# A change to a kernel

A Trainium2 kernel in raw Bass. Each change is traced through the code before it is run; then its result is given, and at the end why.

## The inputs

From the reference program:

~~~python
kernel_name = 'mk_xattn_ffn_d2_seqx_r8_6b52ad'
~~~

The reference program's inputs, by name, type and shape:

~~~text
x: float32 [8, 128, 512]
ctx_4096: float32 [8, 128, 512]
L0_xattn_Wt: float32 [128, 128]
L0_xattn_Wp: float32 [128, 128]
L0_xattn_Wg: float32 [128, 128]
L0_xattn_Wz: float32 [128, 16]
L0_xattn_gn_w: float32 [128]
L0_xattn_gn_b: float32 [128]
L0_ffn_weight_q: float32 [512, 512]
L0_ffn_fp8_scales: float32 [2048]
L0_ffn_bias: float32 [512]
L1_xattn_Wq: float32 [1536, 512]
L1_xattn_Wk: float32 [384, 512]
L1_xattn_Wv: float32 [384, 512]
L1_xattn_Wo: float32 [512, 1536]
L1_ffn_kernel: float32 [512, 512]
L1_ffn_bias: float32 [512]
~~~

## The kernel

This version passes the check below. Parts that the changes do not touch are left out, as marked.

~~~python
# ... lines 1 to 4 stand in the diff
F32R = mybir.dt.float32r
BF16 = mybir.dt.bfloat16
ALU = mybir.AluOpType
ACT = mybir.ActivationFunctionType
AX = mybir.AxisListType
P = 128
B = 8
D = 512
KC = D // P
GROUPS = 8
GROUP = P // GROUPS
H, KV, HD = 16, 4, 96
G = H // KV
HQ, HKV = H * HD, KV * HD
S = 2 * P
EPS = 1e-5
SCALE = HD ** -0.5
BOUND8, BOUND16 = 127.0, 32767.0
# ... lines 23 to 37 stand in the diff
def wait_apart(eng, sem, count, passed):
    eng.wait_ge(sem, count)
    eng.sem_inc(passed, 1)
class Steps:
    def __init__(self, eng, sem, b, per):
        self.eng, self.sem, self.b, self.per, self.k = eng, sem, b, per, 0
    def done(self, ins):
        self.k += 1
        ins.then_inc(self.sem, 1)
    def settle(self):
        self.eng.wait_ge(self.sem, self.k if self.per is None else upto(self.b, self.per, self.k))
# ... lines 49 to 52 left out
def products(nc, out, pairs):
    last = None
    n = len(pairs)
    for i, ((lh, ll), (rh, rl)) in enumerate(pairs):
        nc.tensor.matmul(out, lh, rh, start=(i == 0), stop=False)
        nc.tensor.matmul(out, lh, rl, start=False, stop=False)
        last = nc.tensor.matmul(out, ll, rh, start=False, stop=(i == n - 1))
    return last
# ... lines 61 to 88 stand in the diff
        def sem(name):
            return sem_in(name, stack)
        group_ones = sb("group_ones", [P, P])
        l0_sb = sb("l0_sb", [P, 3, P])
        wz_blocks = sb("wz_blocks", [P, P])
        wzt_sb = sb("wzt_sb", [P, P])
# ... lines 95 to 105 stand in the diff
        gn_in = sb("gn_in", [P, PASSES, 2, PASS])
        att_mu = sb("att_mu", [P, PASSES, 2, PASS])
        dev, gvar = sb("dev", [P, B]), sb("gvar", [P, B])
        gn_s, gn_t = sb("gn_s", [P, B]), sb("gn_t", [P, B])
        minus_half = sb("minus_half", [P, PASS])
        small = sb("small", [P, 16])
        const_in, l0_in, wz_in, gn_in_dma = sem("const_in"), sem("l0_in"), sem("wz_in"), sem("gn_in_dma")
# ... lines 113 to 122 stand in the diff
        p_mm, p_out, g_mm, weighed, z_mm, z_out = (
            sem("p_mm"), sem("p_out"), sem("g_mm"), sem("weighed"), sem("z_mm"), sem("z_out"))
        gn_ready, gn_mm, dev_ready, dev_mm, gvar_ready, gn_rstd, gn_done = (
            sem("gn_ready"), sem("gn_mm"), sem("dev_ready"), sem("dev_mm"), sem("gvar_ready"), sem("gn_rstd"),
            sem("gn_done"))
        y_out = sem("y_out")
        ln1_mv, ln1_rstd, ln1_done, bias_done = sem("ln1_mv"), sem("ln1_rstd"), sem("ln1_done"), sem("bias_done")
        ln_t_mm, ln_t_out, ffn_mm, x2_done = sem("ln_t_mm"), sem("ln_t_out"), sem("ffn_mm"), sem("x2_done")
# ... lines 131 to 133 left out
        c_rows = ctx.rearrange("b c d -> (b c) d")
        k_raw = cs[:, 0:KC, :]
        k_max, k_diag, k_ones = cs[:, 4, :], cs[:, 5:7, :], cs[:, 7, 0:P]
        def group(i):
# ... lines 138 to 148 stand in the diff
                def rows_in(dst, src, i, arrived):
                    for b in group(i):
                        sp.dma_start(dst[:, b, :], src[b * P:(b + 1) * P, :]).then_inc(arrived[b], 16)
                rows_in(xs, x_rows, 0, x_in)
                sp.dma_start(l0_sb[:], l0_w.rearrange("w k o -> k w o")).then_inc(l0_in, 16)
                sp.wait_ge(zeroed, 1)
                for g in range(GROUPS):
                    at = slice(g * GROUP, (g + 1) * GROUP)
                    sp.dma_start(wz_blocks[at, at], wz_t[g]).then_inc(wz_in, 16)
# ... lines 158 to 160 left out
                sp.dma_start(gn_w[:], gn[0]).then_inc(gn_in_dma, 16)
                sp.dma_start(gn_b[:], gn[1]).then_inc(gn_in_dma, 16)
                sp.dma_start(ident[:], consts[:, 0:P]).then_inc(const_in, 16)
                sp.dma_start(group_ones[:], consts[:, P:2 * P]).then_inc(const_in, 16)
                sp.dma_start(ffn_sb[:], ffn_w.rearrange("(k p) n -> p k n", p=P)).then_inc(ffn_in, 16)
# ... lines 166 to 183 stand in the diff
                nc.gpsimd.memset(minus_half[:], -0.5).then_inc(pool_step, 1)
                roots = [0]
                def inverse_root(dst, src, i, sem_out):
                    at = slice(i * PASS, (i + 1) * PASS)
                    roots[0] += 1
                    nc.gpsimd.tensor_scalar(var_eps[:, at], src, EPS, None, ALU.add).then_inc(pool_step, 1)
                    pool.wait_ge(pool_step, 1 + roots[0])
                    nc.gpsimd.tensor_tensor(dst[:, at], var_eps[:, at], minus_half[:], ALU.pow).then_inc(sem_out, 1)
# ... lines 192 to 203 left out
                def biases(i):
                    for b in group(i):
                        pool.wait_ge(ln1_done, b + 1)
                        nc.gpsimd.tensor_tensor(xs[:, b, :], xs[:, b, :], ffn_bias_sb[:], ALU.add)\
                            .then_inc(bias_done, 1)
                def units(first, last):
# ... lines 210 to 238 stand in the diff
                        nc.scalar.copy(t[:, b, :], psum[:, b % PASS, :]).then_inc(p_out, 1)
                def z_copy(i):
                    for b in group(i):
                        act.wait_ge(z_mm, b + 1)
                        act.wait_ge(weighed, b + 1)
                        nc.scalar.copy(t[:, b, :], psum[:, b % PASS, :]).then_inc(z_out, 1)
# ... lines 245 to 249 left out
                def ln_t_copy(first, last):
                    for b in range(first, last):
# ... lines 252 to 258 stand in the diff
                p_copy(0)
# ... lines 260 to 283 stand in the diff
                def columns(i):
                    return slice(i * PASS, (i + 1) * PASS)
                def moments(i, src, waits):
                    for b in group(i):
                        waits(b)
                        ins = nc.vector.bn_stats(stats[:, b, :], src[:, b, :])
                    s.done(ins)
                    s.settle()
                def aggregate(i, sem_out):
                    for b in group(i):
                        ins = nc.vector.bn_aggr(mv[:, b, :], stats[:, b, :])
# ... lines 295 to 299 left out
                def normalise(i, sem_in_, sem_out):
                    v.wait_ge(sem_in_, i + 1)
                    for b in group(i):
                        nc.vector.tensor_scalar(t[:, b, :], xs[:, b, :], mv[:, b, 0:1], rstd[:, b:b + 1],
                                                ALU.subtract, ALU.mult).then_inc(sem_out, 1)
                def weigh(first, last):
                    for b in range(first, last):
                        v.wait_ge(p_out, b + 1)
                        v.wait_ge(g_mm, b + 1)
                        bank = psum[:, PASS + b % PASS, :]
                        nc.vector.tensor_tensor_reduce(
# ... lines 311 to 320 stand in the diff
                    s.done(nc.vector.tensor_copy(att_mu[:, i, 0, :], psum[:, GN_BANK, 0:PASS]))
                    s.done(nc.vector.tensor_scalar(att_mu[:, i, 1, :], psum[:, GN_BANK, PASS:2 * PASS],
                                                   1.0 / GROUP, None, ALU.mult))
# ... lines 324 to 329 left out
                    nc.vector.tensor_tensor(dev[:, at], gvar[:, at], mv[:, at, 1], ALU.add).then_inc(dev_ready, 1)
# ... lines 331 to 335 left out
                def group_affine(i):
# ... lines 337 to 348 left out
                def first_sum(i):
                    v.wait_ge(sum_done, (i + 1) * PASS)
                    for b in group(i):
                        v.wait_ge(y_out, b + 1)
                        s.done(nc.vector.tensor_tensor(xs[:, b, :], xs[:, b, :], t[:, b, :], ALU.add))
                    moments(i, xs, lambda b: s.settle())
                    aggregate(i, ln1_mv)
                def second_sum(first, last):
                    for b in range(first, last):
                        v.wait_ge(bias_done, b + 1)
                        v.wait_ge(ffn_mm, b + 1)
                        nc.vector.tensor_tensor(xs[:, b, :], psum[:, PASS + b % PASS, :], xs[:, b, :], ALU.add)\
                            .then_inc(x2_done, 1)
                def units(first, last):
                    for u in range(first, last):
                        if unit_on_dve(u):
                            unit_low(v, nc.vector, u)
# ... lines 366 to 374 left out
                def kernel_maxima():
                    v.wait_ge(kernel_in, 16)
                    nc.vector.tensor_reduce(k_max, k_raw.rearrange("p k n -> p n k"), AX.X, ALU.max,
                                            apply_absolute_value=True).then_inc(kmax_ready, 1)
                def kernel_scales():
# ... lines 380 to 392 left out
                    for n in range(2):
                        for j in range(KC):
                            at = 4 + 4 * n + j
                            ins = nc.vector.tensor_scalar(k_diag[:, n, j * P:(j + 1) * P], ident[:],
                                                          small[:, at:at + 1], None, ALU.mult)
                    ins.then_inc(diag_ready, 1)
                def kernel_quantised():
# ... lines 400 to 408 left out
                    s.done(nc.vector.tensor_scalar(kernel_q[:], k_raw, MAGIC, None, ALU.subtract))
                for i in range(PASSES):
                    moments(i, xs, lambda b: v.wait_ge(x_in[b], 16))
# ... lines 412 to 443 stand in the diff
                def context_weights():
                    pe.wait_ge(l0_in, 16)
# ... lines 446 to 448 left out
                def p_and_g(first, last):
                    for b in range(first, last):
                        pe.wait_ge(ln0_done, b + 1)
                        if b >= PASS:
                            pe.wait_ge(z_out, b + 1 - PASS)
# ... lines 454 to 469 left out
                def group_sums(i):
                    pe.wait_ge(gn_ready, i + 1)
                    if i == 0:
                        pe.wait_ge(const_in, 32)
                    pe.wait_ge(weighed, (i + 1) * PASS)
                    nc.tensor.matmul(psum[:, GN_BANK, 0:2 * PASS], group_ones[:],
                                     gn_in[:, i].rearrange("p a b -> p (a b)"), start=True, stop=True)\
                        .then_inc(gn_mm, 1)
                def deviation_sums(i):
                    pe.wait_ge(dev_ready, i + 1)
                    nc.tensor.matmul(psum[:, GN_BANK, 2 * PASS:3 * PASS], group_ones[:],
                                     dev[:, i * PASS:(i + 1) * PASS], start=True, stop=True).then_inc(dev_mm, 1)
# ... lines 482 to 500 stand in the diff
                        ins = nc.tensor.transpose(psum[:, KMAX_BANK, k * P:(k + 1) * P],
                                                  k_max[:, k * P:(k + 1) * P], ident[:])
                    ins.then_inc(kmax_t, 1)
                def kernel_spread():
                    pe.wait_ge(diag_ready, 1)
                    for n in range(2):
                        nc.tensor.matmul(psum[:, (KSCALE_BANK, KMAX_BANK)[n], :], k_ones, k_diag[:, n, :],
                                         start=True, stop=True).then_inc(spread, 1)
# ... lines 509 to 512 left out
                group_sums(0)
                p_and_g(6, 7)
# ... lines 515 to 533 stand in the diff
    s.settle()
    s.done(nc.vector.tensor_scalar(one[0], one[0], 1.0 / bound, None, ALU.mult))
    s.settle()
    s.done(nc.vector.scalar_tensor_tensor(one[1], one[0], 0.0, one[0], ALU.is_equal, ALU.add))
# ... lines 538 to 545 stand in the diff
        def sem(name):
            return sem_in(name, stack)
# ... lines 548 to 556 stand in the diff
        xq_t = sb("xq_t", [P, KC, P], BF16)
        q_t = sb("q_t", [HD, 2, H, P], F32R)
        k_t = sb("k_t", [HD, 2, KV, S], F32R)
# ... lines 560 to 568 left out
        stats = sb("stats2", [P, 2, 6])
        mv = sb("mv2", [P, 2, 2])
        rstd = sb("rstd2", [P, 2])
# ... lines 572 to 583 stand in the diff
        s_mm, max_done, exp_done, inv_done, scaled = (
            sem("s_mm"), sem("max_done"), sem("exp_done"), sem("inv_done"), sem("scaled"))
# ... lines 586 to 592 left out
        PT_BANK = [4, 5]
        PV_BANK, WO_BANK = 6, 7
        LAT_BANK = 7
        Q_BANK = [2, 3, 0]
        QT_BANK = [4, 5, 1, 6]
        KT_BANK = [7, 5]
# ... lines 599 to 602 left out
        with nc.Block() as block:
            @block.sync
            def _(sp):
                def load_next(n, row):
                    sp.dma_start(x2_next[:], x2_dram[bass.ds(row, P), :]).then_inc(x2n_in, 16)
                    sp.dma_start(ctx_raw[:], ctx_t[bass.ds(n, 1), :, :].rearrange("b (k p) t -> p (b k) t", p=P))\
                        .then_inc(ctx_in, 16)
# ... lines 610 to 618 left out
                def batch(b, last, f):
# ... lines 620 to 626 left out
                    if f is not None:
                        sp.wait_ge(lat_mm, b + 2)
                        sp.wait_ge(ctx_lo, b + 2)
                        load_next(f, following)
                    if last is not None:
                        store(last, before)
# ... lines 633 to 639 stand in the diff
                batch(0, None, 2)
                with sp.Fori(1, B - 2) as b:
                    batch(b, b - 1, b + 2)
                for b in range(B - 2, B):
                    batch(b, b - 1, None)
# ... lines 645 to 652 stand in the diff
                    pool.wait_ge(sem_eps, b + 1)
                    nc.gpsimd.tensor_tensor(rstd[:, place:place + 1], var_eps[:, place:place + 1], minus_half[:],
                                            ALU.pow).then_inc(sem_out, 1)
                def latent_root(n):
                    wait_apart(pool, lat_step, upto(n, 3, 2), pool_passed)
                    inverse_root(n, 0, lat_eps, lat_rstd)
                def ctx_low(n):
                    pool.wait_ge(ctx_hi, n + 1)
                    nc.gpsimd.tensor_tensor(hid[:, LO, :, 0:P], ctx_raw[:], hid[:, HI, :, 0:P].bitcast(F32),
                                            ALU.subtract).then_inc(ctx_lo, 1)
# ... lines 663 to 668 left out
                def quantise_out(b):
# ... lines 670 to 679 left out
                    nc.gpsimd.tensor_tensor(x2_cur[:], work[:], x2_cur[:], ALU.add).then_inc(out_done, 1)
                def project(b, f):
                    if f is not None:
                        latent_root(f)
                    if b is not None:
                        dense_root(b)
                        dense_biased(b)
                    if f is not None:
# ... lines 688 to 696 stand in the diff
                dense_root(B - 1)
            @block.scalar
            def _(act):
                def ctx_high(n):
                    if not isinstance(n, int) or n >= 1:
                        act.wait_ge(v_mm, upto(n, 2, 0))
                    act.wait_ge(ctx_in, upto(n, 16, 16))
                    nc.scalar.copy(hid[:, HI, :, 0:P], ctx_raw[:]).then_inc(ctx_hi, 1)
                def lat_high(n):
                    act.wait_ge(lat_mm, n + 1)
                    nc.scalar.copy(hid[:, HI, :, P:S], psum[:, LAT_BANK, :].rearrange("p (k t) -> p k t", k=KC))\
                        .then_inc(lat_hi, 1)
# ... lines 709 to 711 left out
                def exps(b, g):
# ... lines 713 to 715 left out
                    for h in range(G):
                        ins = nc.scalar.activation(
# ... lines 718 to 767 left out
                def project(n, b, f):
                    qt_high(n, 1)
                    q_copy(n, 2)
                    v_high(n, 0)
                    qt_high(n, 2)
                    qt_high(n, 3)
                    if b is not None:
                        quantised(b)
                    exps(n, 0)
                    exps(n, 1)
                    kt_high(n, 1)
                    v_high(n, 1)
# ... lines 780 to 789 stand in the diff
                with act.Fori(0, B - 2) as b:
                    heads(b, b + 1)
                    project(b + 1, b, b + 2)
                heads(B - 2, B - 1)
                project(B - 1, B - 2, None)
                heads(B - 1, None)
                quantised(B - 1)
# ... lines 797 to 803 stand in the diff
                def lat_normal(n):
                    v.wait_ge(lat_rstd, n + 1)
                    nc.vector.tensor_scalar(x2_next[:], x2_next[:], mv[:, 0, 0:1], rstd[:, 0:1], ALU.subtract,
                                            ALU.mult).then_inc(lat_step, 1)
                def low(dst, src, high, sem_out):
                    nc.vector.tensor_tensor(dst, src, high.bitcast(F32), ALU.subtract).then_inc(sem_out, 1)
                def lat_low(n):
                    v.wait_ge(lat_hi, n + 1)
                    low(hid[:, LO, :, P:S], psum[:, LAT_BANK, :].rearrange("p (k t) -> p k t", k=KC),
                        hid[:, HI, :, P:S], lat_lo)
# ... lines 814 to 820 left out
                def scale_probs(b, g):
# ... lines 822 to 824 left out
                    for h in range(G):
                        at = probs[:, g % 2, h * S:(h + 1) * S]
                        ins = nc.vector.tensor_scalar(at, at, rinv[:, g % 2, h:h + 1], None, ALU.mult)
# ... lines 828 to 890 left out
                def project(n, b, f):
# ... lines 892 to 908 left out
                        scale_out(b, s)
# ... lines 910 to 918 stand in the diff
                    heads(b, b + 1)
                    project(b + 1, b, b + 2)
# ... lines 921 to 929 left out
                last = Steps(v, tail_step, 0, None)
# ... lines 931 to 938 left out
            def _(pe):
                def lat_transpose(n, b):
                    pe.wait_ge(lat_step, upto(n, 3, 3))
                    if b is not None:
                        pe.wait_ge(c_step, upto(b, C_STEPS, SCALED_STEP))
                    for k in range(KC):
                        ins = nc.tensor.transpose(psum[:, LAT_BANK, k * P:(k + 1) * P],
                                                  x2_next[:, k * P:(k + 1) * P], ident[:])
                    ins.then_inc(lat_mm, 1)
# ... lines 948 to 959 left out
                def keys(n, j):
# ... lines 961 to 965 left out
                    for h in range(2):
                        ins = products(nc, psum[0:HD, KT_BANK[j], h * S:(h + 1) * S], [
# ... lines 968 to 1012 left out
                def merge(b, g):
                    for c in range(3):
# ... lines 1015 to 1017 left out
                        first, last = g == 0 and c == 0, g == KV - 1 and c == 2
                        nc.tensor.matmul(psum[:, WO_BANK, :], oh, wh, start=first, stop=False)
                        nc.tensor.matmul(psum[:, WO_BANK, :], oh, wl, start=False, stop=False)
                        ins = nc.tensor.matmul(psum[:, WO_BANK, :], ol, wh, start=False, stop=last)
# ... lines 1022 to 1046 left out
                def dense_transpose(b):
                    pe.wait_ge(xq_done, b + 1)
                    for k in range(KC):
                        ins = nc.tensor.transpose(psum[:, WO_BANK, :].bitcast(BF16)[:, k * P:(k + 1) * P],
                                                  xq[:, k * P:(k + 1) * P], ident16[:])
                    ins.then_inc(xqt_mm, 1)
                def dense(b):
                    pe.wait_ge(xqt_out, b + 1)
                    for k in range(KC):
                        ins = nc.tensor.matmul(psum[:, WO_BANK, :], xq_t[:, k, :], kernel_q[:, k, :], start=(k == 0),
                                               stop=(k == KC - 1))
                    ins.then_inc(y_mm, 1)
# ... lines 1059 to 1064 stand in the diff
                    if b is not None:
                        merge(b, 2)
# ... lines 1067 to 1076 left out
                        dense(b)
                    keys(n, 1)
# ... lines 1079 to 1085 stand in the diff
                query_transpose(0, 0, None)
                project(0, None, 1)
# ... lines 1088 to 1097 left out
def kernel(x, ctx_4096, L0_xattn_Wt, L0_xattn_Wp, L0_xattn_Wg, L0_xattn_Wz, L0_xattn_gn_w, L0_xattn_gn_b,
# ... lines 1099 to 1103 left out
    def chunks(w):
        return np.asarray(w).reshape(-1, P, w.shape[1])
    c = np.ascontiguousarray
    wq, wk, wv = (np.asarray(w).T for w in (L1_xattn_Wq, L1_xattn_Wk, L1_xattn_Wv))
# ... lines 1108 to 1114 stand in the diff
        "ctx": c(ctx_4096),
        "ctx_t": c(np.asarray(ctx_4096).transpose(0, 2, 1)),
        "consts": np.concatenate([np.eye(P), groups[:, None] == groups[None, :]], axis=1).astype(np.float32),
# ... lines 1118 to 1134 left out
~~~

## The check

Each version is built for the chip and then run in the instruction-level simulator with its race detector on. The run must end, and the outputs must be finite and agree with the reference within bounds. A version can fail by a data race, a semaphore race, a deadlock, NaN or inf, wrong values, a read of memory that it has not written, or a refusal by the build. The simulator fills memory that was never written with NaN and refuses most reads of bytes that still belong to an earlier tile.

## Change 1, to the kernel above

~~~diff
--- before.py
+++ after.py
@@ -1,4 +1,5 @@
 from contextlib import ExitStack
+from types import SimpleNamespace
 import concourse.bass as bass
 from concourse import mybir
 F32 = mybir.dt.float32
@@ -23,15 +24,17 @@
 MAGIC = 1.5 * 2.0 ** 23
 PASS = 4
 PASSES = B // PASS
-Q_COL = 0
+O_COL = 0
+Q_COL = O_COL + HQ // P * D
 KV_COL = Q_COL + KC * HQ
-O_COL = KV_COL + KC * 2 * HKV
-W_COLS = O_COL + HQ // P * D
+W_COLS = KV_COL + KC * 2 * HKV
 UNIT = 1024
 UNITS = W_COLS // UNIT
-KERNEL_AFTER = 9
+O_UNITS = Q_COL // UNIT
+KERNEL_AFTER = 12
 GN_BANK = 7
 KMAX_BANK, KSCALE_BANK = 2, 3
+LAT1_BANK = 3
 HI, LO = 0, 1
 def upto(b, per, k):
     return b * per + k
@@ -61,28 +64,44 @@
 def build(nc, x, ctx, ctx_t, consts, l0_w, wz_t, gn, ffn_w, ffn_scales, ffn_bias, weights,
           kernel_w, kernel_bias, out):
     with ExitStack() as stack:
-        def sb(name, shape, dt, where=stack):
+        def sb(name, shape, dt=F32, where=stack):
             return where.enter_context(nc.sbuf_tensor(name, shape, dt))
         def sem(name, where=stack):
             return where.enter_context(nc.semaphore(name))
         x2_dram = nc.dram_tensor("x2_scratch", [B * P, D], F32, kind="Internal").ap()
-        with ExitStack() as raw:
-            w_raw = sb("w_raw", [P, W_COLS], F32, raw)
+        with ExitStack() as early:
+            w_raw = sb("w_raw", [P, W_COLS], F32, early)
         w_lo = sb("w_lo", [P, W_COLS], F32R)
-        w_split = [sb("w_hi", [P, W_COLS], F32R), w_lo]
+        with ExitStack() as early:
+            ffn_hi = sb("ffn_hi", [P, KC, D], F32R, early)
+            with ExitStack() as earliest:
+                scales_sb = sb("scales_sb", [P, KC, D], F32, earliest)
+            ffn_lo = sb("ffn_lo", [P, KC, D], F32R, early)
+            ln_t = sb("ln_t", [P, 2, 2, KC, P], F32R, early)
+        w_hi = sb("w_hi", [P, W_COLS], F32R)
+        w_split = [w_hi, w_lo]
+        hid = sb("hid", [P, 2, KC, S], F32R)
+        ctx_raw = sb("ctx_raw", [P, KC, P])
+        x2_next = sb("x2_next", [P, D])
         ident = sb("ident", [P, P], F32)
         ident16 = sb("ident16", [P, P], BF16)
         kernel_q = sb("kernel_q", [P, KC, D], BF16)
         kernel_scale = sb("kernel_scale", [P, D], F32)
         bias_q = sb("bias_q", [P, D], F32)
         psum = stack.enter_context(nc.psum_tensor("psum", [P, 8, D], F32))
-        phase1(nc, sb, sem, psum, x, ctx, consts, l0_w, wz_t, gn, ffn_w, ffn_scales, ffn_bias, weights,
-               kernel_w, kernel_bias, x2_dram, w_raw, w_split, ident, ident16, kernel_q, kernel_scale, bias_q)
-        phase2(nc, sb, sem, psum, ctx_t, x2_dram, out, w_split, ident, ident16, kernel_q, kernel_scale,
-               bias_q)
-def phase1(nc, sb_in, sem_in, psum, x, ctx, consts, l0_w, wz_t, gn, ffn_w, ffn_scales, ffn_bias,
-           weights, kernel_w, kernel_bias, x2_dram, w_raw, w_split, ident, ident16, kernel_q, kernel_scale,
-           bias_q):
+        both = SimpleNamespace(
+            w_raw=w_raw, w_split=w_split, ident=ident, ident16=ident16, kernel_q=kernel_q,
+            kernel_scale=kernel_scale, bias_q=bias_q, hid=hid, ctx_raw=ctx_raw, x2_next=x2_next,
+            x2_stored=sem("x2_stored"), wo_in=sem("wo_in"), ctx_in=sem("ctx_in"), ctx_hi=sem("ctx_hi"),
+            ctx_lo=sem("ctx_lo"), lat_step=sem("lat_step"), lat_eps=sem("lat_eps"), lat_rstd=sem("lat_rstd"),
+            lat_mm=sem("lat_mm"), lat_hi=sem("lat_hi"), lat_lo=sem("lat_lo"))
+        phase1(nc, sb, sem, psum, x, ctx, ctx_t, consts, l0_w, wz_t, gn, ffn_w, ffn_scales, ffn_bias, weights,
+               kernel_w, kernel_bias, x2_dram, both, ffn_hi, ffn_lo, scales_sb, ln_t)
+        phase2(nc, sb, sem, psum, ctx_t, x2_dram, out, both)
+def phase1(nc, sb_in, sem_in, psum, x, ctx, ctx_t, consts, l0_w, wz_t, gn, ffn_w, ffn_scales, ffn_bias,
+           weights, kernel_w, kernel_bias, x2_dram, both, ffn_hi, ffn_lo, scales_sb, ln_t):
+    w_raw, w_split, ident, ident16 = both.w_raw, both.w_split, both.ident, both.ident16
+    kernel_q, kernel_scale, bias_q = both.kernel_q, both.kernel_scale, both.bias_q
     with ExitStack() as stack:
         def sb(name, shape, dt=F32):
             return sb_in(name, shape, dt, stack)
@@ -95,11 +114,9 @@
         gn_w, gn_b = sb("gn_w", [P, 1]), sb("gn_b", [P, 1])
         ffn_sb = sb("ffn_sb", [P, KC, D])
         ffn_bias_sb = sb("ffn_bias_sb", [P, D])
-        scales_sb = sb("scales_sb", [P, KC, D])
         xs = sb("xs", [P, B, D])
         cs = sb("cs", [P, B, D])
         t = sb("t", [P, B, D])
-        ln_t = sb("ln_t", [P, 2, KC, P])
         stats = sb("stats", [P, B, 6])
         mv = sb("mv", [P, B, 2])
         var_eps, rstd = sb("var_eps", [P, B]), sb("rstd", [P, B])
@@ -113,10 +130,10 @@
         ffn_in, fbias_in, kernel_in, kbias_in = sem("ffn_in"), sem("fbias_in"), sem("kernel_in"), sem("kbias_in")
         x_in = [sem(f"x_in{b}") for b in range(B)]
         c_in = [sem(f"c_in{b}") for b in range(B)]
-        unit_in = [sem(f"unit_in{u}") for u in range(UNITS)]
-        x2_stored = sem("x2_stored")
+        unit_in = [sem(f"unit_in{u}") for u in range(O_UNITS, UNITS)]
         zeroed, ident16_made = sem("zeroed"), sem("ident16_made")
         wzt_mm, wzt_out, ffn_scaled = sem("wzt_mm"), sem("wzt_out"), sem("ffn_scaled")
+        ffn_high, ffn_low, ln_t_lo = sem("ffn_high"), sem("ffn_low"), sem("ln_t_lo")
         unit_hi, unit_lo = sem("unit_hi"), [sem("unit_lo_pool"), sem("unit_lo_dve")]
         step, pool_step = sem("dve_step"), sem("pool_step")
         ln0_mv, ln0_rstd, ln0_done, sum_done = sem("ln0_mv"), sem("ln0_rstd"), sem("ln0_done"), sem("sum_done")
@@ -138,11 +155,13 @@
             return range(i * PASS, (i + 1) * PASS)
         def unit_on_dve(u):
             return int(u % 3 == 2)
+        def unit(u):
+            cols = slice((O_UNITS + u) * UNIT, (O_UNITS + u + 1) * UNIT)
+            return w_raw[:, cols], w_split[HI][:, cols], w_split[LO][:, cols]
         def unit_low(eng, e, u):
             eng.wait_ge(unit_hi, u + 1)
-            low, raw, high = (w[:, u * UNIT:(u + 1) * UNIT] for w in (w_split[LO], w_raw, w_split[HI]))
-            e.tensor_tensor(low, raw, high.bitcast(F32), ALU.subtract)\
-                .then_inc(unit_lo[unit_on_dve(u)], 1)
+            raw, high, low = unit(u)
+            e.tensor_tensor(low, raw, high.bitcast(F32), ALU.subtract).then_inc(unit_lo[unit_on_dve(u)], 1)
         with nc.Block() as block:
             @block.sync
             def _(sp):
@@ -166,18 +185,20 @@
                 sp.dma_start(scales_sb[:].rearrange("p k n -> p (k n)"),
                              ffn_scales.rearrange("k n -> (k n)").partition_broadcast(P)).then_inc(ffn_in, 16)
                 sp.dma_start(ffn_bias_sb[:], ffn_bias.partition_broadcast(P)).then_inc(fbias_in, 16)
-                for u in range(UNITS):
+                sp.dma_start(both.ctx_raw[:],
+                             ctx_t[0].rearrange("(k p) t -> p k t", p=P)).then_inc(both.ctx_in, 16)
+                for u in range(O_UNITS, UNITS):
                     cols = slice(u * UNIT, (u + 1) * UNIT)
                     if u == KERNEL_AFTER:
                         sp.dma_start(bias_q[:], kernel_bias.partition_broadcast(P)).then_inc(kbias_in, 16)
                         sp.wait_ge(sum_done, B)
                         sp.wait_ge(z_mm, B)
                         sp.dma_start(k_raw, kernel_w.rearrange("(k p) n -> p k n", p=P)).then_inc(kernel_in, 16)
-                    sp.dma_start(w_raw[:, cols], weights[:, cols]).then_inc(unit_in[u], 16)
+                    sp.dma_start(w_raw[:, cols], weights[:, cols]).then_inc(unit_in[u - O_UNITS], 16)
+                sp.dma_start(w_raw[:, 0:Q_COL], weights[:, 0:Q_COL]).then_inc(both.wo_in, 16)
                 for b in range(B):
                     sp.wait_ge(x2_done, b + 1)
-                    sp.dma_start(x2_dram[b * P:(b + 1) * P, :], xs[:, b, :]).then_inc(x2_stored, 16)
-                sp.wait_ge(x2_stored, 16 * B)
+                    sp.dma_start(x2_dram[b * P:(b + 1) * P, :], xs[:, b, :]).then_inc(both.x2_stored, 16)
             @block.gpsimd
             def _(pool):
                 nc.gpsimd.memset(wz_blocks[:], 0.0).then_inc(zeroed, 1)
@@ -210,29 +231,58 @@
                     for u in range(first, last):
                         if not unit_on_dve(u):
                             unit_low(pool, nc.gpsimd, u)
+                def dense_low(first, last):
+                    for k in range(first, last):
+                        if k == 0:
+                            pool.wait_ge(ffn_scaled, KC)
+                        pool.wait_ge(ffn_high, k + 1)
+                        nc.gpsimd.tensor_tensor(ffn_lo[:, k], ffn_sb[:, k], ffn_hi[:, k].bitcast(F32),
+                                                ALU.subtract).then_inc(ffn_low, 1)
+                def context_low():
+                    pool.wait_ge(both.ctx_hi, 1)
+                    nc.gpsimd.tensor_tensor(both.hid[:, LO, :, 0:P], both.ctx_raw[:],
+                                            both.hid[:, HI, :, 0:P].bitcast(F32), ALU.subtract)\
+                        .then_inc(both.ctx_lo, 1)
+                def latent_root():
+                    pool.wait_ge(both.lat_step, 2)
+                    nc.gpsimd.tensor_scalar(var_eps[:, 0:1], mv[:, 0, 1:2], EPS, None, ALU.add)\
+                        .then_inc(both.lat_eps, 1)
+                    pool.wait_ge(both.lat_eps, 1)
+                    nc.gpsimd.tensor_tensor(rstd[:, 0:1], var_eps[:, 0:1], minus_half[:, 0:1], ALU.pow)\
+                        .then_inc(both.lat_rstd, 1)
                 ln_root(0, ln0_mv, ln0_rstd)
                 sums(0)
                 ln_root(1, ln0_mv, ln0_rstd)
                 sums(1)
                 gn_root(0)
                 pool.wait_ge(ffn_in, 32)
-                nc.gpsimd.tensor_tensor(ffn_sb[:], ffn_sb[:], scales_sb[:], ALU.mult).then_inc(ffn_scaled, 1)
-                units(0, 1)
+                for k in range(KC):
+                    nc.gpsimd.tensor_tensor(ffn_sb[:, k], ffn_sb[:, k], scales_sb[:, k], ALU.mult)\
+                        .then_inc(ffn_scaled, 1)
+                dense_low(0, 2)
                 ln_root(0, ln1_mv, ln1_rstd)
+                dense_low(2, 4)
                 gn_root(1)
                 pool.wait_ge(fbias_in, 16)
                 biases(0)
-                units(1, 2)
                 ln_root(1, ln1_mv, ln1_rstd)
                 biases(1)
-                units(2, UNITS)
+                units(0, 3)
+                context_low()
+                units(3, 6)
+                latent_root()
+                units(6, UNITS - O_UNITS)
             @block.scalar
             def _(act):
                 def units(first, last):
                     for u in range(first, last):
                         act.wait_ge(unit_in[u], 16)
-                        cols = slice(u * UNIT, (u + 1) * UNIT)
-                        nc.scalar.copy(w_split[HI][:, cols], w_raw[:, cols]).then_inc(unit_hi, 1)
+                        raw, high, _ = unit(u)
+                        nc.scalar.copy(high, raw).then_inc(unit_hi, 1)
+                def dense_high(first, last):
+                    for k in range(first, last):
+                        act.wait_ge(ffn_scaled, k + 1)
+                        nc.scalar.copy(ffn_hi[:, k], ffn_sb[:, k]).then_inc(ffn_high, 1)
                 def p_copy(i):
                     for b in group(i):
                         act.wait_ge(p_mm, b + 1)
@@ -252,7 +302,7 @@
                         act.wait_ge(ln_t_mm, b + 1)
                         if b >= 2:
                             act.wait_ge(ffn_mm, b - 1)
-                        nc.scalar.copy(ln_t[:, b % 2], psum[:, b % 2, :].rearrange("p (k t) -> p k t", k=KC))\
+                        nc.scalar.copy(ln_t[:, b % 2, HI], psum[:, b % 2, :].rearrange("p (k t) -> p k t", k=KC))\
                             .then_inc(ln_t_out, 1)
                 act.wait_ge(wzt_mm, 1)
                 nc.scalar.copy(wzt_sb[:], psum[:, 7, 0:P]).then_inc(wzt_out, 1)
@@ -260,24 +310,30 @@
                 z_copy(0)
                 p_copy(1)
                 y_normal(0)
+                dense_high(0, 1)
                 z_copy(1)
+                dense_high(1, 4)
                 act.wait_ge(const_in, 32)
                 nc.scalar.copy(ident16[:], ident[:]).then_inc(ident16_made, 1)
-                units(0, 2)
+                units(0, 1)
+                ln_t_copy(0, 2)
+                units(1, 2)
+                ln_t_copy(2, 3)
                 y_normal(1)
-                ln_t_copy(0, 2)
+                ln_t_copy(3, 4)
+                act.wait_ge(both.ctx_in, 16)
+                nc.scalar.copy(both.hid[:, HI, :, 0:P], both.ctx_raw[:]).then_inc(both.ctx_hi, 1)
                 units(2, 4)
-                ln_t_copy(2, 3)
+                ln_t_copy(4, 5)
                 units(4, 6)
-                ln_t_copy(3, 4)
+                ln_t_copy(5, 6)
                 units(6, 8)
-                ln_t_copy(4, 5)
-                units(8, 10)
-                ln_t_copy(5, 6)
-                units(10, 12)
                 ln_t_copy(6, 7)
-                units(12, UNITS)
+                units(8, UNITS - O_UNITS)
                 ln_t_copy(7, 8)
+                act.wait_ge(both.lat_mm, 1)
+                nc.scalar.copy(both.hid[:, HI, :, P:S], psum[:, LAT1_BANK, :].rearrange("p (k t) -> p k t", k=KC))\
+                    .then_inc(both.lat_hi, 1)
             @block.vector
             def _(v):
                 s = Steps(v, step, 0, None)
@@ -311,10 +367,35 @@
                             out=bank, in0=bank, in1=t[:, b, :], scale=1.0, scalar=0.0,
                             op0=ALU.mult, op1=ALU.add, accum_out=gn_in[:, b // PASS, 0, b % PASS:b % PASS + 1])\
                             .then_inc(weighed, 1)
-                def z_moments(i):
-                    moments(i, t, lambda b: v.wait_ge(z_out, b + 1))
+                def z_stats(first, last):
+                    for b in range(first, last):
+                        v.wait_ge(z_out, b + 1)
+                        s.done(nc.vector.bn_stats(stats[:, b, :], t[:, b, :]))
+                def z_means(i):
+                    s.settle()
                     aggregate(i, None)
                     nc.vector.tensor_copy(gn_in[:, i, 1, :], mv[:, columns(i), 0]).then_inc(gn_ready, 1)
+                def ln_t_low(first, last):
+                    for b in range(first, last):
+                        v.wait_ge(ln_t_out, b + 1)
+                        nc.vector.tensor_tensor(
+                            ln_t[:, b % 2, LO], psum[:, b % 2, :].rearrange("p (k t) -> p k t", k=KC),
+                            ln_t[:, b % 2, HI].bitcast(F32), ALU.subtract).then_inc(ln_t_lo, 1)
+                def latent_moments():
+                    v.wait_ge(x2_done, 1)
+                    nc.vector.bn_stats(stats[:, 0, :], xs[:, 0, :]).then_inc(both.lat_step, 1)
+                    v.wait_ge(both.lat_step, 1)
+                    nc.vector.bn_aggr(mv[:, 0, :], stats[:, 0, :]).then_inc(both.lat_step, 1)
+                def latent_normal():
+                    v.wait_ge(both.lat_rstd, 1)
+                    nc.vector.tensor_scalar(both.x2_next[:], xs[:, 0, :], mv[:, 0, 0:1], rstd[:, 0:1],
+                                            ALU.subtract, ALU.mult).then_inc(both.lat_step, 1)
+                def latent_low():
+                    v.wait_ge(both.lat_hi, 1)
+                    nc.vector.tensor_tensor(both.hid[:, LO, :, P:S],
+                                            psum[:, LAT1_BANK, :].rearrange("p (k t) -> p k t", k=KC),
+                                            both.hid[:, HI, :, P:S].bitcast(F32), ALU.subtract)\
+                        .then_inc(both.lat_lo, 1)
                 def group_mean(i):
                     at = columns(i)
                     v.wait_ge(gn_mm, i + 1)
@@ -412,32 +493,44 @@
                     aggregate(i, ln0_mv)
                     normalise(i, ln0_rstd, ln0_done)
                 weigh(0, 4)
-                z_moments(0)
+                z_stats(0, 4)
+                z_means(0)
                 group_mean(0)
                 group_variance(0)
                 weigh(4, 6)
                 group_affine(0)
                 weigh(6, 8)
                 first_sum(0)
-                z_moments(1)
+                z_stats(4, 6)
                 normalise(0, ln1_rstd, ln1_done)
+                z_stats(6, 8)
+                z_means(1)
+                ln_t_low(0, 2)
                 group_mean(1)
+                ln_t_low(2, 3)
                 group_variance(1)
+                group_affine(1)
+                ln_t_low(3, 4)
+                first_sum(1)
+                second_sum(0, 1)
+                normalise(1, ln1_rstd, ln1_done)
+                kernel_maxima()
+                ln_t_low(4, 5)
+                second_sum(1, 4)
+                kernel_scales()
+                ln_t_low(5, 6)
+                latent_moments()
+                units(0, 6)
+                kernel_quantised()
+                second_sum(4, 5)
+                ln_t_low(6, 7)
+                second_sum(5, 6)
+                latent_normal()
+                ln_t_low(7, 8)
+                units(6, UNITS - O_UNITS)
                 kernel_bias_quantised()
-                group_affine(1)
-                units(0, 3)
-                first_sum(1)
-                kernel_maxima()
-                normalise(1, ln1_rstd, ln1_done)
-                second_sum(0, 2)
-                units(3, 6)
-                kernel_scales()
-                second_sum(2, 3)
-                kernel_quantised()
-                second_sum(3, 6)
-                units(6, 12)
                 second_sum(6, 7)
-                units(12, UNITS)
+                latent_low()
                 second_sum(7, 8)
             @block.tensor
             def _(pe):
@@ -482,19 +575,32 @@
                 def transpose(b):
                     pe.wait_ge(ln1_done, b + 1)
                     if b >= 2:
-                        pe.wait_ge(ln_t_out, b - 1)
+                        pe.wait_ge(ln_t_lo, b - 1)
                     for k in range(KC):
                         ins = nc.tensor.transpose(psum[:, b % 2, k * P:(k + 1) * P],
                                                   t[:, b, k * P:(k + 1) * P], ident[:])
                     ins.then_inc(ln_t_mm, 1)
                 def ffn(b):
-                    pe.wait_ge(ln_t_out, b + 1)
+                    pe.wait_ge(ln_t_lo, b + 1)
                     if b >= PASS:
                         pe.wait_ge(x2_done, b + 1 - PASS)
+                    else:
+                        pe.wait_ge(gvar_ready, 1)
+                    bank = psum[:, PASS + b % PASS, :]
                     for k in range(KC):
-                        ins = nc.tensor.matmul(psum[:, PASS + b % PASS, :], ln_t[:, b % 2, k, :], ffn_sb[:, k, :],
-                                               start=(k == 0), stop=(k == KC - 1))
+                        if b == 0:
+                            pe.wait_ge(ffn_low, k + 1)
+                        high, low = (ln_t[:, b % 2, part, k, :] for part in (HI, LO))
+                        nc.tensor.matmul(bank, high, ffn_hi[:, k, :], start=(k == 0), stop=False)
+                        nc.tensor.matmul(bank, high, ffn_lo[:, k, :], start=False, stop=False)
+                        ins = nc.tensor.matmul(bank, low, ffn_hi[:, k, :], start=False, stop=(k == KC - 1))
                     ins.then_inc(ffn_mm, 1)
+                def latent_transpose():
+                    pe.wait_ge(both.lat_step, 3)
+                    for k in range(KC):
+                        ins = nc.tensor.transpose(psum[:, LAT1_BANK, k * P:(k + 1) * P],
+                                                  both.x2_next[:, k * P:(k + 1) * P], ident[:])
+                    ins.then_inc(both.lat_mm, 1)
                 def kernel_maxima_rows():
                     pe.wait_ge(kmax_ready, 1)
                     for k in range(KC):
@@ -515,19 +621,27 @@
                 deviation_sums(0)
                 p_and_g(7, 8)
                 z(1)
-                group_sums(1)
-                deviation_sums(1)
                 transpose(0)
                 transpose(1)
-                pe.wait_ge(ffn_scaled, 1)
-                for b in range(B):
-                    if b == 2:
-                        kernel_maxima_rows()
-                    elif b == 4:
-                        kernel_spread()
-                    ffn(b)
-                    if b + 2 < B:
-                        transpose(b + 2)
+                ffn(0)
+                group_sums(1)
+                transpose(2)
+                transpose(3)
+                deviation_sums(1)
+                ffn(1)
+                ffn(2)
+                ffn(3)
+                transpose(4)
+                transpose(5)
+                kernel_maxima_rows()
+                ffn(4)
+                transpose(6)
+                ffn(5)
+                transpose(7)
+                kernel_spread()
+                ffn(6)
+                latent_transpose()
+                ffn(7)
 def quant_scale(nc, s, src, small, at, bound):
     one = [small[:, at + n:at + n + 1] for n in range(3)]
     s.done(nc.vector.tensor_reduce(one[0], src, AX.X, ALU.max, apply_absolute_value=True))
@@ -538,8 +652,13 @@
     s.settle()
     s.done(nc.vector.reciprocal(one[2], one[1]))
     s.settle()
-def phase2(nc, sb_in, sem_in, psum, ctx_t, x2_dram, out, w_split, ident, ident16, kernel_q,
-           kernel_scale, bias_q):
+def phase2(nc, sb_in, sem_in, psum, ctx_t, x2_dram, out, both):
+    w_raw, w_split, ident, ident16 = both.w_raw, both.w_split, both.ident, both.ident16
+    kernel_q, kernel_scale, bias_q = both.kernel_q, both.kernel_scale, both.bias_q
+    hid, ctx_raw, x2_next = both.hid, both.ctx_raw, both.x2_next
+    ctx_in, ctx_hi, ctx_lo, lat_step, lat_eps, lat_rstd, lat_mm, lat_hi, lat_lo = (
+        both.ctx_in, both.ctx_hi, both.ctx_lo, both.lat_step, both.lat_eps, both.lat_rstd, both.lat_mm,
+        both.lat_hi, both.lat_lo)
     with ExitStack() as stack:
         def sb(name, shape, dt=F32):
             return sb_in(name, shape, dt, stack)
@@ -548,9 +667,6 @@
         def weight(col, k, cols, start, width):
             at = col + k * cols + start
             return [w_split[p][:, at:at + width] for p in (HI, LO)]
-        hid = sb("hid", [P, 2, KC, S], F32R)
-        ctx_raw = sb("ctx_raw", [P, KC, P])
-        x2_next = sb("x2_next", [P, D])
         x2_cur = sb("x2_cur", [P, D])
         work = sb("work", [P, D])
         xq = sb("xq", [P, D], BF16)
@@ -572,12 +688,11 @@
         small = sb("small2", [P, 8])
         minus_half, var_eps = sb("minus_half2", [P, 1]), sb("var_eps2", [P, 2])
         pool_passed, dve_passed, sp_passed = sem("pool_passed2"), sem("dve_passed2"), sem("sp_passed")
-        pool_ready, lat_eps, c_eps = sem("pool_ready"), sem("lat_eps"), sem("c_eps")
-        ctx_in, x2n_in, x2c_in, stored = sem("ctx_in"), sem("x2n_in"), sem("x2c_in"), sem("stored")
+        pool_ready, c_eps = sem("pool_ready"), sem("c_eps")
+        x2n_in, x2c_in, stored = sem("x2n_in"), sem("x2c_in"), sem("stored")
+        wo_hi, wo_lo = sem("wo_hi"), sem("wo_lo")
         moved = [[sem(f"moved_{parity}{c}") for c in range(3)] for parity in range(2)]
-        lat_step, lat_rstd, c_rstd, c_step = sem("lat_step"), sem("lat_rstd"), sem("c_rstd"), sem("c_step")
-        ctx_hi, ctx_lo, lat_mm, lat_hi, lat_lo = (
-            sem("ctx_hi"), sem("ctx_lo"), sem("lat_mm"), sem("lat_hi"), sem("lat_lo"))
+        c_rstd, c_step = sem("c_rstd"), sem("c_step")
         v_mm, v_hi, v_lo = sem("v_mm"), sem("v_hi"), sem("v_lo")
         q_mm, q_out, qt_mm, qt_hi, qt_lo = sem("q_mm"), sem("q_out"), sem("qt_mm"), sem("qt_hi"), sem("qt_lo")
         kt_mm, kt_hi, kt_lo = sem("kt_mm"), sem("kt_hi"), sem("kt_lo")
@@ -633,7 +748,7 @@
                     sp.dma_start(x2_cur[:], x2_dram[bass.ds(this, P), :]).then_inc(x2c_in, 16)
                     move(b, 2)
                     move(b, 3)
-                load_next(0, 0)
+                sp.wait_ge(both.x2_stored, 16 * B)
                 sp.wait_ge(lat_mm, 1)
                 sp.wait_ge(ctx_lo, 1)
                 load_next(1, P)
@@ -645,8 +760,6 @@
                 store(B - 1, (B - 1) * P)
             @block.gpsimd
             def _(pool):
-                nc.gpsimd.memset(minus_half[:], -0.5).then_inc(pool_ready, 1)
-                pool.wait_ge(pool_ready, 1)
                 def inverse_root(b, place, sem_eps, sem_out):
                     nc.gpsimd.tensor_scalar(var_eps[:, place:place + 1], mv[:, place, 1:2], EPS, None, ALU.add)\
                         .then_inc(sem_eps, 1)
@@ -688,9 +801,19 @@
                         ctx_low(f)
                     if b is not None:
                         quantise_out(b)
-                latent_root(0)
-                ctx_low(0)
-                project(None, 1)
+                def wo_low(u):
+                    pool.wait_ge(wo_hi, u + 1)
+                    cols = slice(u * UNIT, (u + 1) * UNIT)
+                    nc.gpsimd.tensor_tensor(w_split[LO][:, cols], w_raw[:, cols], w_split[HI][:, cols].bitcast(F32),
+                                            ALU.subtract).then_inc(wo_lo, 1)
+                wo_low(0)
+                pool.wait_ge(both.x2_stored, 16 * B)
+                nc.gpsimd.memset(minus_half[:], -0.5).then_inc(pool_ready, 1)
+                pool.wait_ge(pool_ready, 1)
+                latent_root(1)
+                for u in range(1, O_UNITS):
+                    wo_low(u)
+                ctx_low(1)
                 with pool.Fori(0, B - 2) as b:
                     project(b, b + 2)
                 project(B - 2, None)
@@ -780,10 +903,17 @@
                     if f is not None:
                         ctx_high(f)
                         lat_high(f)
-                ctx_high(0)
-                lat_high(0)
+                def wo_high(first, last):
+                    for u in range(first, last):
+                        cols = slice(u * UNIT, (u + 1) * UNIT)
+                        nc.scalar.copy(w_split[HI][:, cols], w_raw[:, cols]).then_inc(wo_hi, 1)
+                act.wait_ge(both.wo_in, 16)
+                wo_high(0, 2)
+                act.wait_ge(both.x2_stored, 16 * B)
                 kt_high(0, 0)
+                wo_high(2, 4)
                 q_copy(0, 0)
+                wo_high(4, O_UNITS)
                 q_copy(0, 1)
                 qt_high(0, 0)
                 project(0, None, 1)
@@ -797,7 +927,7 @@
             @block.vector
             def _(v):
                 def lat_moments(n):
-                    v.wait_ge(x2n_in, upto(n, 16, 16))
+                    v.wait_ge(x2n_in, upto(n, 16, 0))
                     nc.vector.bn_stats(stats[:, 0, :], x2_next[:]).then_inc(lat_step, 1)
                     wait_apart(v, lat_step, upto(n, 3, 1), dve_passed)
                     nc.vector.bn_aggr(mv[:, 0, :], stats[:, 0, :]).then_inc(lat_step, 1)
@@ -910,9 +1040,6 @@
                     kt_low(n, 1)
                     scale_probs(n, 1)
                     v_low(n, 1)
-                lat_moments(0)
-                lat_normal(0)
-                lat_low(0)
                 kt_low(0, 0)
                 project(0, None, 1)
                 with v.Fori(0, B - 2) as b:
@@ -1059,6 +1186,7 @@
                 def project(n, b, f):
                     if b is not None:
                         pe.wait_ge(kt_lo, upto(n, 2, 1))
+                        pe.wait_ge(wo_lo, O_UNITS)
                         merge(b, 0)
                         merge(b, 1)
                     query_transpose(n, 1, b)
@@ -1079,7 +1207,6 @@
                     values(n, 1)
                     if f is not None:
                         lat_transpose(f, b)
-                lat_transpose(0, None)
                 keys(0, 0)
                 queries(0, 0, None)
                 queries(0, 1, None)
@@ -1108,7 +1235,7 @@
     wo = np.asarray(L1_xattn_Wo).T.reshape(KV, G, HD, D)
     wo = np.concatenate([wo[:, :3], wo[:, 3].reshape(KV, 3, HD // 3, D)], axis=2).reshape(-1, P, D)
     kv = np.concatenate([chunks(wk), chunks(wv)], axis=2)
-    weights = np.concatenate([w.transpose(1, 0, 2).reshape(P, -1) for w in (chunks(wq), kv, wo)], axis=1)
+    weights = np.concatenate([w.transpose(1, 0, 2).reshape(P, -1) for w in (wo, chunks(wq), kv)], axis=1)
     groups = np.arange(P) // GROUP
     arrays = {
         "x": c(x),
~~~

### Trace

1. Hunks in order.
- Constants: `O_COL = 0`, Q_COL = 6*512 = 3072 (HQ // P = 1536/128 = 12, so 12*512 = 6144), so Q_COL = 6144. KV_COL = 6144 + 4*1536 = 12288; W_COLS = 12288 + 4*2*384 = 15360; UNITS = 15; O_UNITS = 6; KERNEL_AFTER = 12; LAT1_BANK = 3.
- `build`: buffers w_raw, ffn_hi/lo, scales_sb and ln_t are allocated in inner stacks that close, so later tensors overlay them; hid, ctx_raw, x2_next and eleven semaphores become shared.
- Phase 1 SP: first context load, units 6..14, Wo load on `wo_in`, no final wait on x2_stored.
- Phase 1 Pool, ACT, DVE, PE: FFN split high/low, latent for batch 0 prepared.
- Phase 2: Wo split at the start; batch 0 preambles removed; x2_stored waits.
- Host: weights ordered wo, q, kv.

2. Overlay. Bytes per partition: w_raw 61440, at 0. It closes, and `w_lo` of 61440 follows in the same place. Does w_lo overwrite raw before reading? `low` writes the same columns it reads from `raw`, element for element, at one address: an in-place subtract. This existed before, with w_raw and w_lo at equal offsets. ACT reads raw into high first, and unit_low waits `unit_hi`. That closes units.

3. Second overlay: after w_lo at 61440, ffn_hi takes 4*512*4 = 8192 (61440..69632). scales_sb takes 69632..77824, closes, and ffn_lo takes the same 69632..77824. ln_t takes 2*2*4*128*4 = 8192, 77824..86016. Then the stack closes and w_hi takes 61440..122880. So ffn_hi, ffn_lo and ln_t lie under w_hi columns 0..6143: 24576 bytes = 6144 columns, exactly O_UNITS units. Phase 1 units write columns 6144 and up. So the overlap falls on Wo's high part only, written in phase 2. That matches the shape of the design.

4. scales_sb against ffn_lo: `ffn_lo[:, k]` is written over scales_sb[:, k]. `dense_low` at k == 0 waits `ffn_scaled` KC, after all four scalings completed. Closed by `pool.wait_ge(ffn_scaled, KC)`.

5. Space. Shared: 122880 + hid 2*4*256*4 = 8192, ctx_raw 2048, x2_next 2048, ident 512, ident16 256, kernel_q 4096, kernel_scale 2048, bias_q 2048: 144128. Phase 1: xs, cs, t 16384 each = 49152; ffn_sb 8192; ffn_bias 2048; group_ones 512, l0 1536, wz 1024; the sum is 206592. Small ones: gn_w, gn_b 8; stats 192; mv 64; var_eps and rstd 64; gn_in and att_mu 128; dev, gvar, gn_s, gn_t 128; minus_half 16; small 64: about 664, total 207256 before padding. The limit of about 208 KiB is 212992. Before the change the sum was 122880 + 11... with scales_sb and ln_t (8192 + 4096) in phase 1, and without the 12288 of hid, ctx_raw and x2_next: the same 207256 total. So the printed sum is unchanged: removed 12288, added 12288. Phase 2 keeps the same total, since the three tensors only moved outward. Space closes on arithmetic.

6. Semaphores: units fall from 15 to 9 (minus 6); ffn_high, ffn_low, ln_t_lo, wo_in, wo_hi, wo_lo added (plus 6). The shared eleven stay live during phase 1, nine of them formerly phase 2 only. Phase 1 holds const_in to gn_in_dma 4, ffn etc. 4, x_in and c_in 16, unit_in 9, and about 50 others: below the 256 on the core, of which some are reserved.

7. End of phase 1. SP no longer waits `x2_stored`. Block exit ordering of engines is not printed, but DMAs may be outstanding: x2 stores read xs, and `wo_in` writes w_raw. Who in phase 2 writes bytes of phase 1's freed tensors (xs)? Phase 2 tensors start at the same offset, 144128. ACT waits `wo_in`, writes w_hi, then waits `x2_stored` before kt_high. Pool's `wo_low(0)` writes w_lo only, then waits. SP waits `x2_stored` before load_next. DVE's first is `kt_low(0, 0)`, which follows ACT's kt_high after that wait. PE's `keys(0, 0)` reads hid and weights and writes PSUM, no phase 2 SBUF. Every first writer closes on an x2_stored wait, directly or through kt_high.

8. Wo high over ffn_hi and ln_t: `wo_high(0, 2)` in phase 2 writes columns 0..2047, under ffn_hi, last read by PE's ffn(7). second_sum(7, 8) waits ffn_mm 8, and DVE ends phase 1 after it. ACT has no printed wait of its own on ffn_mm 8 before `wo_high`; only `wo_in`. Does the Block boundary order it? The previous version's phase 2 wrote phase 1 bytes (hid by ACT after ctx_in), with no direct semaphore wait on phase 1 consumers, so nc.Block likely joins engines at exit. The new text rests on that same join. Only DMA escapes it, and DMA is what the new waits cover.

9. The Wo DMA writes w_raw columns 0..6143, aliasing w_lo columns 0..6143, SBUF 0..24576. Nobody else uses those bytes in phase 1. wo_low(u) waits `wo_hi` u+1, whose ACT copy followed `wo_in`. Pool reads raw that a DMA wrote, ordered through ACT. PE: `merge` waits `wo_lo` 6 only if b is not None. First call project(0, None, 1); the first merge of batch 0 may sit elsewhere, in heads or in project(1, 0, ...). The printed `merge(b, 0)` and `merge(b, 2)` are under b. Inside Fori the wait on 6 is satisfied constantly. wo_lo of 6 implies wo_hi of 6.

10. Latent counts. lat_step: phase 1 gives bn_stats 1, aggr 2, normal 3. Phase 2 upto(n, 3, 1) for n = 1 is 4: agrees. lat_eps 1, lat_rstd 1; `inverse_root(1...)` waits 2: agrees. lat_mm 1, ctx_hi 1, ctx_lo 1, lat_hi 1, lat_lo 1, ctx_in 16; load_next(1, P) gives 32 and ctx_high(1) waits 32. x2n_in no longer has batch 0's increment, so `upto(n, 16, 0)` at n = 1 is 16: agrees. dve_passed and pool_passed: wait_apart increments them but no printed line waits on an absolute count.

11. Pool phase 2 order: latent_root(1), wo_low 1..5, ctx_low(1) replaces project(None, 1), which for b None did latent_root(f) and ctx_low(f); lines 688 on between are guarded by f. wo_low(1..5) needs wo_hi 6, on ACT before q_copy(0, 1). latent_root(1) waits DVE lat_moments(1), inside DVE project(0, None, 1). Does that wait on Pool's wo_low? Nothing before merge does, and load_next(1) needs only lat_mm 1 and ctx_lo 1. No cycle: ACT's wo_high waits on nothing but wo_in and x2_stored.

12. PSUM phase 1. Bank 3 (LAT1_BANK) is also KSCALE_BANK (n = 0). `latent_transpose` follows kernel_spread on PE. Who reads bank 3? kernel_quantised on DVE reads the spread; DVE order has it before `latent_normal()`, whose lat_step 3 PE waits. Closed. Banks 2 and 3 earlier: p/z use banks 0..3, kernel_maxima_rows after z_out through earlier chains; transposes 0 and 1 write banks 0 and 1 once held by z of b = 4, 5: `transpose(0)` waits ln1_done 1.

13. Does ln1_done 1 imply z_copy of b = 4 has read bank 0? DVE order: first_sum(0), `z_stats(4, 6)`, which waits z_out 5 and 6, then `normalise(0, ln1_rstd, ln1_done)`. So ln1_done 1 is after z_out 6: banks 0 and 1 are free. Bank 2, 3 for kernel maxima: kernel_maxima is after z_stats(6, 8). Closed.

14. Does that order deadlock? z_copy(1) on ACT runs after y_normal(0) and dense_high(0, 1); the latter waits Pool's ffn_scaled 1, after gn_root(0), which precedes. z_copy(1) also needs weigh(6, 8), before z_stats. Pool: dense_low(0, 2) needs ffn_high 2, after z_copy(1): z(1) is already enabled. Pool then ln_root(0, ln1). No cycle. group_sums(1) on PE comes after ffn(0): ffn(0) needs ln_t_lo 1, DVE `ln_t_low(0, 2)` precedes group_mean(1); needs ln_t_out 2 from ACT before y_normal(1). ffn(0) needs ffn_low 4: Pool dense_low(2, 4) before gn_root(1). Fine. ACT units(0, 1) wait only DMA.

15. ffn(b) banks 4..7. ffn(0) in bank 4 waits gvar_ready 1; z reads of g via weigh: bank 4 is last read by weigh(4), done before. ffn(3) targets bank 7, which is GN_BANK: its wait is `gvar_ready` 1 only, while group 1's sums lie in bank 7. PE order: deviation_sums(1), ffn(1), ffn(2), ffn(3). DVE reads bank 7 in group_mean(1) before dev_ready 2, then group_variance(1) after dev_mm 2, and it is that read that increments gvar_ready to 2.

16. So does anything keep ffn(3) behind group_variance(1)'s read? ffn(3) also waits ln_t_lo 4, issued by `ln_t_low(3, 4)`, after group_variance(1) and group_affine(1) on DVE. group_affine(1) waits gn_rstd, which needs gvar_ready 2, so the read completed. Closed. For group 0 and bank 7: p_and_g(7, 8) follows group_sums(0) and deviation_sums(0) on PE and waits `gvar_ready` 1, which group_variance(0)'s read increments.
- group_sums(1) in bank 7 against weigh(7): it waits `weighed` 8. Closed.

17. ln_t slots: ln_t_copy(b) at b >= 2 waits ffn_mm b-1, so HI slot b % 2 is free; ffn(b-2) itself waited ln_t_lo b-1, so DVE has read HI and PSUM. transpose(b) waits ln_t_lo b-1. PE order: transposes 2, 3 after ffn(0): transpose(3) waits ln_t_lo 2, given. ACT ln_t_copy(3, 4) waits ffn_mm 2, from ffn(1), which PE reaches after deviation_sums(1), which waits dev_ready 2 from DVE group_mean(1). DVE then runs `ln_t_low(2, 3)` before group_variance(1), needing ln_t_out 3, from ACT ln_t_copy(2, 3), needing ffn_mm 1. Good. y_normal(1) on ACT sits between and waits for group_affine(1), on DVE after group_variance(1): reachable. DVE ln_t_low(3, 4) needs ln_t_copy(3, 4) after y_normal(1): reachable. transpose(4) needs ln1_done 5, after first_sum(1) and `second_sum(0, 1)`, which needs ffn_mm 1 and bias_done 1.

18. Later order: ffn(4) waits ln_t_lo 5 and x2_done 1, and PE's kernel_maxima_rows before it waits kmax_ready, before ln_t_low(4, 5) on DVE. second_sum(1, 4) needs ffn_mm 4: PE is past ffn(3). kernel_scales needs kmax_t: given. ln_t_low(5, 6) needs transpose(5), ln_t_copy(5, 6), ffn_mm 4: fine; ACT units(4, 6) wait DMA. units on SP from 12 wait sum_done and z_mm, long met. kernel_quantised needs spread, on PE after ffn(5) and transpose(7): ffn(5) waits ln_t_lo 6 and x2_done 2; transpose(7) waits ln_t_lo 6. Given. DVE units(0, 6) need unit_hi 6: ACT units(4, 6), before ln_t_copy(5, 6): fine. second_sum(4, 5) needs bias_done 5: Pool biases(1) precedes units. Pool latent_root waits lat_step 2, before DVE units(0, 6). latent_low waits lat_hi, ACT after ln_t_copy(7, 8), which needs ffn_mm 6; latent_transpose follows ffn(6), which needs ln_t_lo 7 and x2_done 3. No cycle.

19. Reused small tensors: latent_moments writes stats[:, 0] and mv[:, 0], last read by normalise(0) and Pool's ln_root(0), long finished through ln1_rstd and ln1_done. group_mean reads earlier. rstd[:, 0:1] and var_eps[:, 0:1] written by Pool latent_root: normalise(0) has read rstd, and Pool's biases(0) waits ln1_done 1; lat_step 2 also follows normalise on DVE and bn_stats waits x2_done 1, whose ffn(0) waited ln1_done through transpose(0). Closed. `latent_normal` reads xs[:, 0] beside the SP store, both reads.

20. ident, needed by PE transpose(0), is under const_in 32 in group_sums(0). z_stats: s.done per instruction, `s.settle()` in z_means before aggregate. In z_means, the copy of mv follows aggregate's own left-out settle, as before. `first_sum` counts in Steps automatically.

21. Host order: wo first, then chunks of wq, then kv, matching O_COL 0, Q_COL 6144, KV_COL 12288. SP unit slices 6..14 match `unit(u)` with O_UNITS + u.

22. Phase 2 reads of phase 1 products: keys reads hid HI/LO of batch 0 and unit weights. Its waits on lat_lo and ctx_lo counts are already met. PSUM bank 7 KT for keys(0, 0): second_sum(7, 8) read it before the block join. Units are finished at the join likewise. Dropped lat_transpose(0) removes PE's first LAT_BANK write; query_transpose and keys waits keep their counts.

23. Weighing. The riskiest access is ACT's `wo_high` into the bytes of ffn_hi, ffn_lo and ln_t, ordered by the block join, with `act.wait_ge(both.wo_in, 16)` for the DMA; second is ffn(3) into bank 7, closed by ln_t_lo 4. Remaining doubt lies in left-out lines of phase 2 and in whether the race detector accepts the x2_stored chain. No fault was met, so a pass is the forecast.

Verdict before the run: it passes the check (chance of passing: 70 in 100).

### Result

The version passed the check.

## Why change 1 passed

A near version failed with a data race:

~~~text
RaceCondition: Single-core race (core 0)
WRITE(k_t) without proper synchronization with prior op READ(xs) that updates x2_stored to 80, but this WRITE only waited on x2_stored >= 0. The prior op is SDMA packets on HWDGE queue of SP (qSPDynamicHW) engines 0,1,2,3,4,5,6,7,8,9,10,11,12,13,14,15 (#49 on engine 0).
Prior Instruction I-109 :  SP DMACopy wait:S[x2_done]>=5 out=[dt.float32@x2_scratch_set+262144:[[512, 128], [1, 512]]] in=[dt.float32@xs_set+2048:[[4096, 128], [1, 512]]] queue=qSPDynamicHW mode=Copy oob_is_err=True cce_op=AluOpType.bypass single_packet=False ant_dge_precooked=True  update:S[x2_stored]+=16
[cut]
~~~

From that version to this one:

~~~diff
--- before.py
+++ after.py
@@ -761,6 +761,4 @@
             @block.gpsimd
             def _(pool):
-                nc.gpsimd.memset(minus_half[:], -0.5).then_inc(pool_ready, 1)
-                pool.wait_ge(pool_ready, 1)
                 def inverse_root(b, place, sem_eps, sem_out):
                     nc.gpsimd.tensor_scalar(var_eps[:, place:place + 1], mv[:, place, 1:2], EPS, None, ALU.add)\
@@ -810,4 +808,7 @@
                                             ALU.subtract).then_inc(wo_lo, 1)
                 wo_low(0)
+                pool.wait_ge(both.x2_stored, 16 * B)
+                nc.gpsimd.memset(minus_half[:], -0.5).then_inc(pool_ready, 1)
+                pool.wait_ge(pool_ready, 1)
                 latent_root(1)
                 for u in range(1, O_UNITS):
@@ -909,4 +910,5 @@
                 act.wait_ge(both.wo_in, 16)
                 wo_high(0, 2)
+                act.wait_ge(both.x2_stored, 16 * B)
                 kt_high(0, 0)
                 wo_high(2, 4)
~~~

The weakest place is the boundary between the phases. Phase 1's SP block no longer ends with `sp.wait_ge(x2_stored, 16 * B)`, so its stores may still be reading `xs` while phase 2 writes tensors laid over those bytes.

The near version shows this. The message pairs a write of `k_t` with the store that brings x2_stored to 80, the fifth (5 × 16), and says the write had waited only for 0. `k_t`'s first writer is, by its name and place, ACT in `kt_high(0, 0)`, whose body is left out. The passing version adds `act.wait_ge(both.x2_stored, 16 * B)`, that is 128, directly before it. The same wait now precedes Pool's memset of `minus_half`, which the near version issued at block start. The message does not name that memset. If tensors are placed in the order of their declarations, `minus_half2` lies above `k_t`, which already ends past `xs`, so this second wait was probably not needed against the stores.

Work before these waits, `wo_high(0, 2)` and `wo_low(0)`, touches only `w_split` and `w_raw`, outside `xs`. DVE's first call, `kt_low(0, 0)`, presumably waits for the high copy; its body is left out.

The rule comes from the message and from the Trainium skill's page on DMA: only the full completion count shows that a DMA has finished. The order of compute instructions across the boundary rests on the block, whose code is not printed. The chip was not run.

The trace in hindsight. The forecast was right. Step 7 decided it: it asks who first overwrites freed `xs` bytes and closes on the x2_stored waits. Step 23 nevertheless ranks the compute-ordered `wo_high` first and lists the x2_stored chain as a doubt; the near run shows that chain was the tight one.

Step 1: "Q_COL = 6*512 = 3072" is false, corrected there to 12 × 512 = 6144. Step 11: "needs only lat_mm 1 and ctx_lo 1" omits `sp.wait_ge(both.x2_stored, 16 * B)`; "waits on nothing but wo_in and x2_stored" omits that later `wo_high` calls queue behind `kt_high(0, 0)` and `q_copy(0, 0)`.

Steps 12, 15 and 16 rest on left-out kernel_quantised, group and z lines, step 9 on heads; step 8 infers the block join. The pass settles these for the simulator.

To carry over. When a wait for outstanding DMA stores is moved from the end of one phase into the next, list each engine's first write to bytes those stores still read, and check that the full-count wait precedes it, directly or through another engine's semaphore.
